# A change to a kernel

A Trainium2 kernel in raw Bass. Each change is traced through the code before it is run; then its result is given, and at the end why.

## The inputs

From the reference program:

~~~python
kernel_name = 'mk_sandwich_d1_jaxref_r4_a9b903'
_drawn_inputs = setup_inputs
def setup_inputs(seed: int=0):
    np.random.seed(seed)
    _w = jnp.asarray
    def _L0_attn_setup():
        import jax, jax.numpy as jnp
        import numpy as np
        N_HEADS = 16
        WINDOW = 64
        GLOBAL_IDX = np.array([0])
        def _global_local_mask(seq_len):
            i = jnp.arange(seq_len)[:, None]
            j = jnp.arange(seq_len)[None, :]
            g = jnp.asarray(GLOBAL_IDX)
            row_global = jnp.isin(jnp.arange(seq_len), g)
            allowed = (jnp.abs(i - j) <= WINDOW) | row_global[:, None] | row_global[None, :]
            return allowed
        key = jax.random.key(seed)
        ks = jax.random.split(key, 9)
        B, S, D = (1, 512, 256)
        w = 0.02
        return {'x': jax.random.normal(ks[0], (B, S, D), jnp.float32), 'Wq': jax.random.normal(ks[1], (D, D), jnp.float32) * w, 'bq': jnp.zeros((D,), jnp.float32), 'Wk': jax.random.normal(ks[2], (D, D), jnp.float32) * w, 'bk': jnp.zeros((D,), jnp.float32), 'Wv': jax.random.normal(ks[3], (D, D), jnp.float32) * w, 'bv': jnp.zeros((D,), jnp.float32), 'Wo': jax.random.normal(ks[4], (D, D), jnp.float32) * w, 'bo': jnp.zeros((D,), jnp.float32)}
    _L0_attn_in = _L0_attn_setup()
    def _L0_ffn_setup():
        import jax, jax.numpy as jnp
        import numpy as np
        B, N, D = (4, 512, 256)
        SPARSITY = 0.01
        key = jax.random.key(seed)
        k1, k2, k3 = jax.random.split(key, 3)
        x = jax.random.normal(k1, (B, N, D), dtype=jnp.float32)
        spatial = jax.random.normal(k2, (D, D), dtype=jnp.float32) * 0.02
        freq = jnp.fft.fft(spatial, axis=-1)
        k = int(D * SPARSITY)
        mag = jnp.abs(freq)
        kth = jax.lax.top_k(mag, k)[0][:, -1:]
        w_sparse = jnp.where(mag >= kth, freq, 0.0 + 0j)
        bias = jax.random.normal(k3, (D,), dtype=jnp.float32) * 0.01
        return {'x': x, 'w_freq_real': jnp.real(w_sparse).astype(jnp.float32), 'w_freq_imag': jnp.imag(w_sparse).astype(jnp.float32), 'bias': bias}
    _L0_ffn_in = _L0_ffn_setup()
    _d = {'L0_attn_x': _L0_attn_in['x'], 'L0_attn_Wq': _L0_attn_in['Wq'], 'L0_attn_bq': _L0_attn_in['bq'], 'L0_attn_Wk': _L0_attn_in['Wk'], 'L0_attn_bk': _L0_attn_in['bk'], 'L0_attn_Wv': _L0_attn_in['Wv'], 'L0_attn_bv': _L0_attn_in['bv'], 'L0_attn_Wo': _L0_attn_in['Wo'], 'L0_attn_bo': _L0_attn_in['bo'], 'L0_ffn_w_freq_real': _L0_ffn_in['w_freq_real'], 'L0_ffn_w_freq_imag': _L0_ffn_in['w_freq_imag'], 'L0_ffn_bias': _L0_ffn_in['bias']}
    _x0 = _d['L0_attn_x']
    _d['L0_attn_x'] = jax.random.normal(jax.random.fold_in(jax.random.key(seed), 1), (1, 4096, 256), dtype=_x0.dtype)
    del _x0
    return _d
def setup_inputs(seed=0):
    import zlib
    import numpy as np
    out = dict(_drawn_inputs(seed))
    spreads = {'L0_attn_bq': (0.0, 0.8),
     'L0_attn_bk': (0.0, 0.8),
     'L0_attn_bv': (0.0, 0.1),
     'L0_attn_bo': (0.0, 0.1)}
    factors = {'L0_attn_Wq': 7.05, 'L0_attn_Wk': 6.71, 'L0_ffn_bias': 7.063}
    for name, (base, spread) in spreads.items():
        noise = np.random.default_rng([zlib.crc32(name.encode()), seed]).standard_normal(out[name].shape)
        drawn = base * np.exp(spread * noise) if base else spread * noise
        out[name] = jnp.asarray(drawn.astype(out[name].dtype))
    for name, factor in factors.items():
        out[name] = (out[name] * factor).astype(out[name].dtype)
    return out
~~~

## The kernel

This version passes the check below. Parts that the changes do not touch are left out, as marked.

~~~python
from contextlib import ExitStack
import numpy as np
import concourse.bass as bass
from concourse import mybir
F32 = mybir.dt.float32
BF16 = mybir.dt.bfloat16
ALU = mybir.AluOpType
ACT = mybir.ActivationFunctionType
AX = mybir.AxisListType
S, D, H = 4096, 256, 16
DH = D // H
DV = DH + 1
WIN = 64
P = 128
EPS = 1e-5
NEG = -1e30
SCALE = DH ** -0.5
DC = D // P
NT = S // P
# ... lines 20 to 22 left out
B1 = C1 // P
C2 = 256
NF = S // C2
BF = C2 // P
KF = C2 + 2 * WIN
RING = 4
BODY = RING * BF
# ... lines 30 to 58 left out
S_Z3 = 25
S_RES = 26
S_OUT = 28
Q0_MAX = 17
Q0_ALL_MAX = 18
Q0_LESS = 19
Q0_EXP = 20
Q0_PV = 34
Q0_OWN = 35
Q0_SUM = 36
Q0_DIV = 37
assert Q0_DIV < NG * BODY + S_T2
def build(nc, x, Wq, bq, Wk, bk, Wv, bv, Wo, bo, w_re, w_im, ff_bias, ident_d, ident_b_d, mask_d, krows_d,
          cos_d, sin_d,
          nsin_d, own_head_d, out):
    q_parts = nc.dram_tensor("q_parts", [NF, 3, D, C2], BF16, kind="Internal").ap()
    k_parts = nc.dram_tensor("k_parts", [3, D, SP_], BF16, kind="Internal").ap()
    ident_b_d, mask_d, krows_d = (table.bitcast(BF16) for table in (ident_b_d, mask_d, krows_d))
    v_rows = nc.dram_tensor("v_rows", [SP_, H * DV], F32, kind="Internal").ap()
    ctx = ExitStack()
    with ctx:
        def sb(name, shape, dt=F32):
            return ctx.enter_context(nc.sbuf_tensor(name, shape, dt))
        def sem(name):
            return ctx.enter_context(nc.semaphore(name))
# ... lines 84 to 93 stand in the diff
        q_st = sb("q_st", [P, RING, H, C2], BF16)
        k_st = sb("k_st", [P, RING, H, KF], BF16)
        frame_in = [sem(f"frame_in{i}") for i in range(RING)]
        qk_out = [sem(f"qk_out{i}") for i in range(4)]
        v_out = [sem(f"v_out{i}") for i in range(2)]
        minus_half = sb("minus_half", [P, B1])
        psA = ctx.enter_context(nc.psum_tensor("psA", [P, 2, 512], F32))
        psB = [ctx.enter_context(nc.psum_tensor(f"psB{i}", [P, 512], F32)) for i in range(2)]
        psV = ctx.enter_context(nc.psum_tensor("psV", [P, 512], F32))
        psT = ctx.enter_context(nc.psum_tensor("psT", [P, 512], F32))
        psX = ctx.enter_context(nc.psum_tensor("psX", [P, 512], F32))
        psY = ctx.enter_context(nc.psum_tensor("psY", [P, 512], F32))
        first_scores = sb("first_scores", [P, NT, 2, H])
        e0 = sb("e0", [P, NT, 32])
        ones = sb("ones", [P, P])
        own_head = sb("own_head", [P, H])
        b = dict(locals())
        with ExitStack() as own:
            stage1(nc, own, b)
        with ExitStack() as own:
            stage2(nc, own, b)
def stage1_stored(eng, b):
    for w in range(2):
        eng.wait_ge(b["v_out"][w], 16 * (N1 // 2 + 1))
    for w in range(4):
        eng.wait_ge(b["qk_out"][w], OUTS[w % 2] * (N1 // 2 + 1))
def load_frame(sp, b, f, r):
    q_src = b["q_parts"][bass.ds(f, 1)].rearrange("a t (d h) n -> (a t) d (h n)", h=H)
    k_src = b["k_parts"][:, :, bass.ds(f * C2, KF)].rearrange("t (d h) n -> (t d) h n", h=H)
    for row, count, t in ((0, 3, 0), (3, 2, 1), (5, 1, 2)):
        sp.dma_start(b["q_st"][DH * row:DH * (row + count), r, :, :].rearrange("p h n -> p (h n)"),
                     q_src[t:t + 1].broadcast_to([count, DH, H * C2])).then_inc(b["frame_in"][r], 16)
    for row, count in ((0, 3), (3, 2), (5, 1)):
        sp.dma_start(b["k_st"][DH * row:DH * (row + count), r, :, :], k_src[0:DH * count]).then_inc(b["frame_in"][r], 16)
    sp.dma_start(b["k_st"][R_PAD:R_MAX + 2, r, :, :],
                 b["krows_d"][:, bass.ds(f * C2, KF)].rearrange("r (a n) -> r a n", a=1)
                 .broadcast_to([3, H, KF])).then_inc(b["frame_in"][r], 16)
def stage1(nc, own, b):
    def sb(name, shape, dt=F32):
        return own.enter_context(nc.sbuf_tensor(name, shape, dt))
    part = sb("part", [P, 2, 2, 3, DC, C1], BF16)
    vrow = sb("vrow", [P, 2, B1, H, DV])
    xc = sb("xc", [P, 2, B1, D])
    hc = sb("hc", [P, 2, B1, D])
    hT = sb("hT", [P, 2, DC, C1])
    full = sb("full", [P, 2, DC, C1])
    left = sb("left", [P, 2, 2, DC, C1])
    w_plain = sb("w_plain", [P, 2, DC + 1, D])
    h0 = full[:, 1, 0, 0:DC * P].rearrange("p (c n) -> p c n", c=DC)
    spare = left[:, 1].rearrange("p w o n -> p (w o n)")
    row0 = spare[:, 0:2 * D].rearrange("p (i n) -> p i n", i=2)
    prod = spare[:, 2 * D:2 * D + 2 * (DC + 1) * D].rearrange("p (i c n) -> p i c n", i=2, c=DC + 1)
    w_first = sb("w_first", [P, DC + 1, 2, H])
    zb = sb("zb", [P, 3 * DC * WIN], BF16)
    zf = sb("zf", [WIN, H * DV])
    st1 = sb("st1", [P, B1, 6])
    mv1 = sb("mv1", [P, B1, 2])
# ... lines 151 to 167 stand in the diff
        eng.wait_ge(s[name], n + CREDIT.get(name, 0))
    def apart(eng):
        eng.sem_inc(s["passed"], 1)
    def chunks(eng, body):
        with eng.Fori(0, PAIRS - 1) as i:
            for par in range(2):
                body(i * 2 + par, par, i, False)
        for par in range(2):
            body(N1 - 2 + par, par, PAIRS - 1, True)
    @block.sync
    def _(sp):
        for w in range(4):
            sp.sem_inc(qk_out[w], OUTS[w % 2])
        for w in range(2):
            sp.sem_inc(v_out[w], 16)
        for name, n in CREDIT.items():
            sp.sem_inc(s[name], n)
        def load(c, par):
            after(sp, "h_done", c - 1)
            sp.dma_start(xc[:, par, :, :],
                         b["x"][0, bass.ds(c * C1, C1), :].rearrange("(j p) d -> p j d", p=P)).then_inc(x_in[par], 16)
        def body(c, par, use, last):
            if not last:
                load(c + 2, par)
            elif par == 0:
                for f in (0, 1):
                    load_frame(sp, b, f, f)
            after(sp, "part3_done", c * 2 + 1)
            for i in range(C1 // C2):
                sp.dma_start(b["q_parts"][bass.ds(c * (C1 // C2) + i, 1)].rearrange("a t (o p) n -> p (a t o) n", p=P),
                             part[:, par, 0, :, :, i * C2:(i + 1) * C2].rearrange("p t o n -> p (t o) n"))\
                    .then_inc(qk_out[2 * par], 16)
# ... lines 200 to 206 stand in the diff
            sp.dma_start(dst, src).then_inc(s[signal], 16)
        rows = "(c p) n -> p c n"
        for name, src in (("wre", "w_re"), ("cosm", "cos_d"), ("nsin", "nsin_d"), ("wim", "w_im"), ("sinm", "sin_d")):
            fetch(b[name][:, :, :], b[src].rearrange(rows, p=P), "im_in" if name in ("wim", "sinm") else "re_in")
            if name == "cosm":
                load(0, 0)
        fetch(b["ident"][:, :], b["ident_d"], "ident_in")
        for i, name in enumerate(("bq", "bk")):
            for c in range(DC):
                sp.dma_start(b["bqk"][:, i, c:c + 1], b[name].rearrange("(h d) -> d h", d=DH)[c * DH // DC:(c + 1) * DH // DC],
# ... lines 217 to 224 stand in the diff
        fetch(b["wo"][:, :, :], b["Wo"].rearrange(rows, p=P), "consts_in")
        for dst, src in (("bo_all", "bo"), ("bf_all", "ff_bias")):
            fetch(b[dst][:, :], b[src].rearrange("(a n) -> a n", a=1).broadcast_to([P, D]), "consts_in")
        fetch(b["ident_b"][:, :], b["ident_b_d"], "consts_in")
        fetch(b["own_head"][:, :], b["own_head_d"], "consts_in")
        for i in range(2):
            fetch(b["mask_b"][:, i * 2 * WIN:(i + 1) * 2 * WIN], b["mask_d"], "consts_in")
        fetch(b["q_st"][R_PAD:R_PAD + 1, :, :, :].rearrange("p r h n -> p (r h) n"),
              b["krows_d"][1:2, 0:C2].rearrange("r (a n) -> r a n", a=1).broadcast_to([1, RING * H, C2]), "consts_in")
        sp.wait_ge(s["zeros_set"], 2)
        for at in (0, WIN + S):
            fetch(b["k_parts"][:, :, at:at + WIN].rearrange("t (c p) n -> p (t c) n", p=P),
                  zb[:, :].rearrange("p (t n) -> p t n", n=WIN), "pads_out")
            fetch(b["v_rows"][at:at + WIN, :], zf[:, :], "pads_out")
        sp.wait_ge(s["pads_out"], 16 * 4)
        chunks(sp, body)
        sp.wait_ge(s["consts_in"], 16 * 8)
    @block.vector
    def _(dve):
        def norm(c, par, use):
            dve.wait_ge(x_in[par], use * 16 + 16)
            for j in range(B1):
                nc.vector.bn_stats(st1[:, j, :], xc[:, par, j, :]).then_inc(s["stats_done"], 1)
            for j in range(B1):
                after(dve, "stats_done", c * B1 + j + 1)
                apart(dve)
                nc.vector.bn_aggr(mv1[:, j, :], st1[:, j, :]).then_inc(s["aggr_done"], 1)
            after(dve, "aggr_done", c * B1 + B1)
            nc.vector.tensor_scalar(ve1[:, :], mv1[:, :, 1], EPS, None, ALU.add).then_inc(s["var_done"], 1)
            after(dve, "rstd_done", c + 1)
            after(dve, "turned", c - 1)
            for j in range(B1):
                op = nc.vector.tensor_scalar(hc[:, par, j, :], xc[:, par, j, :], mv1[:, j, 0:1], rs1[:, j:j + 1],
                                             ALU.subtract, ALU.mult)
            op.then_inc(s["h_done"], 1)
            after(dve, "h_done", c + 1)
        def body(c, par, use, last):
            if not (last and par == 1):
                norm(c + 1, 1 - par, use + par)
            for w in range(2):
                after(dve, "part1_done", c * 2 + w + 1)
                after(dve, "part3_done", c * 2 + w - 3)
                nc.vector.tensor_tensor(left[:, par, w], full[:, w], part[:, par, w, 0], ALU.subtract)\
# ... lines 268 to 286 stand in the diff
        for i, dst in enumerate((b["grT"], b["giT"])):
            dve.wait_ge(s["g_done"], i + 1)
            for o in range(DC):
                nc.vector.tensor_copy(dst[:, o, :], psG[i][o][:, 0:D]).then_inc(s["g_copied"], 1)
        dve.wait_ge(s["rows_in"], 32)
# ... lines 292 to 298 stand in the diff
            nc.vector.tensor_tensor(prod[:, i], w_plain[:, i],
                                    row0[:, i, :].rearrange("p (a n) -> p a n", a=1).broadcast_to([P, DC + 1, D]), ALU.mult)\
                .then_inc(s["prod_done"], 1)
        for i in range(2):
            dve.wait_ge(s["prod_done"], i + 1)
# ... lines 304 to 311 stand in the diff
    @block.gpsimd
    def _(pool):
        def rstd(c):
            after(pool, "var_done", c + 1)
            nc.gpsimd.tensor_tensor(rs1[:, :], ve1[:, :], b["minus_half"][:, :], ALU.pow).then_inc(s["rstd_done"], 1)
        def body(c, par, use, last):
            if not (last and par == 1):
                rstd(c + 1)
            for w in range(2):
                after(pool, "part2_done", c * 2 + w + 1)
                nc.gpsimd.tensor_tensor(part[:, par, w, 2], left[:, par, w], part[:, par, w, 1], ALU.subtract)\
                    .then_inc(s["part3_done"], 1)
        nc.gpsimd.memset(b["minus_half"][:, :], -0.5).then_inc(s["half_set"], 1)
        nc.gpsimd.memset(zb[:, :], 0.0).then_inc(s["zeros_set"], 1)
        nc.gpsimd.memset(zf[:, :], 0.0).then_inc(s["zeros_set"], 1)
        ones = vrow[:, :, :, :, DH:DV].rearrange("p a j h d -> p (a j h) d")
        nc.gpsimd.memset(ones, 1.0).then_inc(s["ones_set"], 1)
        pool.wait_ge(s["half_set"], 1)
        rstd(0)
        chunks(pool, body)
    @block.scalar
# ... lines 333 to 339 stand in the diff
                act.wait_ge(s["qk_done"], c * 2 + w + 1)
                after(act, "left_done", c * 2 + w - 1)
                act.wait_ge(qk_out[2 * par + w], OUTS[w] * use + OUTS[w])
                for o in range(DC):
                    for dst in (full[:, w, o, :], part[:, par, w, 0, o, :]):
                        op = nc.scalar.activation(dst, psQK[w][o][:, :], ACT.Identity, bias=b["bqk"][:, w, o:o + 1],
                                                  scale=(SCALE, 1.0)[w])
# ... lines 347 to 352 stand in the diff
                nc.scalar.copy(dst[:, c, :].rearrange("p (e h) -> p e h", h=H),
                               w_plain[:, i, c, :].rearrange("p (h e) -> p e h", h=H)).then_inc(s["ordered"], 1)
        hT_copy(0, 0)
        after(act, "hT_copied", 1)
        nc.scalar.copy(h0[:, :, :], hT[:, 0, :, 0:1].broadcast_to([P, DC, P])).then_inc(s["h0_set"], 1)
        act.wait_ge(s["bias_set"], 1)
        act.wait_ge(s["bias_in"], 64)
        chunks(act, body)
    @block.tensor
    def _(pe):
        def turn(c, par):
            after(pe, "h_done", c + 1)
            after(pe, "hT_copied", c)
            for j in range(B1):
                for d in range(DC):
                    op = nc.tensor.transpose(b["psA"][:, d, j * P:(j + 1) * P], hc[:, par, j, d * P:(d + 1) * P],
                                             b["ident"][:, :])
            op.then_inc(s["turned"], 1)
        def body(c, par, use, last):
            after(pe, "hT_copied", c + 1)
# ... lines 373 to 379 stand in the diff
                                              start=(d == 0), stop=(d == DC - 1))
                op.then_inc(s["qk_done"], 1)
# ... lines 382 to 400 stand in the diff
            pe.wait_ge(s[signal], 16 * count)
            for g in range(2):
                for o in range(DC):
                    for c in range(DC):
                        mm = nc.tensor.matmul(psG[g][o][:, 0:D], w[:, c, o * P:(o + 1) * P], factors[g][:, c, :],
                                              start=(i + c == 0), stop=(i == 1 and c == DC - 1))
                if i == 1:
                    mm.then_inc(s["g_done"], 1)
        pe.wait_ge(s["ident_in"], 16)
        turn(0, 0)
        pe.wait_ge(s["ordered"], 2 * DC)
        pe.wait_ge(s["wv_in"], 32)
        pe.wait_ge(s["g_copied"], 2 * DC)
# ... lines 414 to 420 stand in the diff
    def sb(name, shape, dt=F32):
        return own.enter_context(nc.sbuf_tensor(name, shape, dt))
    q_st, k_st, frame_in = b["q_st"], b["k_st"], b["frame_in"]
    prob = sb("prob", [P, NG, 4, 2, P])
    x1 = sb("x1", [P, 4, D])
    att = sb("att", [P, 2, D])
    z1 = sb("z1", [P, 2, D])
    h2 = sb("h2", [P, 2, D])
    yff = sb("yff", [P, 2, D])
    z3 = sb("z3", [P, 2, D])
    res = sb("res", [P, 2, D])
    oslot = sb("oslot", [P, NG, P])
    v_st = sb("v_st", [P, RING, BF + 1, H, DV])
    v0_all = sb("v0_all", [P, H, DV])
    nmax = sb("nmax", [P, 2, BF, H])
    gsc = sb("gsc", [P, 2, BF, H])
    ngsc = sb("ngsc", [P, BF, H])
    nshift = sb("nshift", [P, BF, H])
    hilo = sb("hilo", [P, 2, BF, 2, H], BF16)
    shift = sb("shift", [P, BF, H])
    earg = sb("earg", [P, 2, BF, H])
    eglob = sb("eglob", [P, RING, BF, H])
    shiftT = sb("shiftT", [2 * H, 2, C2], BF16)
    gpart = sb("gpart", [P, 2, H, DV])
    osum = sb("osum", [P, 2, H, DV])
# ... lines 446 to 457 left out
    TILES = -(-NT // 3)
    v_all = [k_st[:, r, :, :].rearrange("p h n -> p (h n)").bitcast(F32)[:, 0:min(TILES, NT - r * TILES) * H * DV]
# ... lines 460 to 463 left out
    s = {n: own.enter_context(nc.semaphore(n)) for n in (
# ... lines 465 to 470 left out
        "exp_done",
        "sel_done",
        "pv_done",
        "ov_done",
        "t1_done",
        "gp_done",
        "osum_done",
        "rden_done", "on_done",
        "t2_done",
        "e2_done",
        "wo_done",
        "att_read",
        "x1_done",
        "t3_done",
        "e3_done",
        "ff_done",
        "ff_read",
        "res_done",
        "m_done",
        "m_set",
        "q0_max",
        "q0_all_max",
        "q0_less",
        "q0_exp",
        "q0_pv",
# ... lines 496 to 502 stand in the diff
    v_in = [own.enter_context(nc.semaphore(f"v_in{i}")) for i in range(RING)]
    x_in = [own.enter_context(nc.semaphore(f"xblock_in{i}")) for i in range(4)]
    shift_in = [own.enter_context(nc.semaphore(f"shift_in{i}")) for i in range(2)]
    out_st = [own.enter_context(nc.semaphore(f"out_st{i}")) for i in range(2)]
    v0_in = own.enter_context(nc.semaphore("v0_in"))
    block = own.enter_context(nc.Block())
    BODIES = NT // BODY
    SLOTS = NG * BODY
    def after(eng, name, n):
        eng.wait_ge(s[name], n + CREDIT.get(name, 0))
    def apart(eng):
        eng.sem_inc(s["passed"], 1)
    def bodies(eng, step):
        for slot in range(SLOTS):
            step(slot, 0, True, False)
        with eng.Fori(1, BODIES - 1) as i:
            for slot in range(SLOTS):
                step(slot, i, False, False)
        for slot in range(SLOTS + S_OUT + 1):
            step(slot, BODIES - 1, False, True)
    def main(slot):
        return divmod(slot, NG) if slot < SLOTS else None
    def at(slot, offset, first, last):
        k, rest = divmod(slot - offset, NG)
# ... lines 527 to 534 left out
    def residuals(eng, compute, slot, i, first, last):
        base = i * BODY
        if (k := at(slot, S_X1, first, last)) is not None:
# ... lines 538 to 543 left out
            compute.tensor_tensor(x1[:, k % 4, :], z1[:, p, :], xin[:, k % 4, :], ALU.add).then_inc(s["x1_done"], 1)
        if (k := at(slot, S_RES, first, last)) is not None:
# ... lines 546 to 550 left out
            compute.tensor_tensor(res[:, p, :], z3[:, p, :], x1[:, k % 4, :], ALU.add).then_inc(s["res_done"], 1)
    @block.sync
    def _(sp):
# ... lines 554 to 558 left out
        def load_v(f, r):
            sp.dma_start(v_st[:, r, :, :, :].rearrange("p t h d -> p t (h d)"),
                         b["v_rows"][bass.ds(f * C2, (BF + 1) * P), :].rearrange("(t p) n -> p t n", p=P))\
                .then_inc(v_in[r], 16)
        def load_x(n, k):
            sp.dma_start(xin[:, k % 4, :], b["x"][0, bass.ds(n * P, P), :]).then_inc(x_in[k % 4], 16)
# ... lines 565 to 569 left out
        def step(slot, i, first, last):
# ... lines 571 to 582 left out
            elif k in (1, 3, 5) and last:
                r = k // BF
                after(sp, "b_done", 8 * (base + k) + 8)
                sp.dma_start(v_all[r].rearrange("p (t n) -> p t n", n=H * DV),
                             b["v_rows"][WIN + r * TILES * P:WIN + min(NT, (r + 1) * TILES) * P, :].rearrange("(t p) n -> p t n", p=P))\
                    .then_inc(s["v_all_in"], 16)
# ... lines 589 to 593 left out
            if k is not None:
                after(sp, "res_done", base + k + 1)
                if k < BODY:
                    sp.dma_start(b["out"][0, bass.ds((base + k) * P, P), :], res[:, k % 2, :]).then_inc(out_st[k % 2], 16)
                else:
                    sp.dma_start(b["out"][0, 0:1, :], res[0:1, k % 2, :]).then_inc(out_st[k % 2], 16)
        sp.dma_start(v0_all[:, :, :].rearrange("p h d -> p (h d)"),
                     b["v_rows"][WIN:WIN + 1, :].broadcast_to([P, H * DV])).then_inc(v0_in, 16)
# ... lines 602 to 609 left out
        sp.wait_ge(out_st[0], 16 * (NT // 2 + 2))
        sp.wait_ge(out_st[1], 16 * (NT // 2 + 1))
    @block.tensor
    def _(pe):
        def maxima(i, km, u):
            m, use, bank = i * BODY + km, i + km // BODY, u % 2
            r, j = km // BF % RING, km % BF
            after(pe, "a_read", 8 * m + u - 1)
            if u == 0:
                pe.wait_ge(frame_in[r], 16 * FRAME_DMAS * (use + 1))
# ... lines 620 to 640 left out
        def scores(n, k, u):
            r, j = k // BF % RING, k % BF
            after(pe, "exp_done", 8 * n + u - 1)
            for hh in range(2):
                for t in range(2):
                    c = (hh * 2 + t) * P
                    op = nc.tensor.matmul(b["psB"][u % 2][:, c:c + P],
# ... lines 648 to 650 left out
        def values(n, k, g):
# ... lines 652 to 655 left out
            for t in range(2):
                for hq in range(4):
                    op = nc.tensor.matmul(b["psV"][32 * hq:32 * hq + DV, g * P:g * P + P], v_st[:, r, j + t, 4 * g + hq, :],
                                          prob[:, g, hq, t, :], start=(t == 0), stop=(t == 1), skip_group_check=True)
            op.then_inc(s["pv_done"], 1)
        def step(slot, i, first, last):
            base = i * BODY
            if main(slot):
# ... lines 664 to 667 left out
                elif k == LEAD and g == 2:
                    after(pe, "a_read", 8 * NT)
# ... lines 670 to 696 left out
            if (k := at(slot, S_T1, first, last)) is not None:
# ... lines 698 to 700 left out
                for g in range(NG):
                    op = nc.tensor.transpose(b["psT"][:, g * P:g * P + P], oslot[:, g, :], b["ident"][:, :])
# ... lines 703 to 711 left out
            if last and slot == Q0_PV:
                after(pe, "a_read", 8 * NT)
                pe.wait_ge(s["q0_exp"], 1)
                pe.wait_ge(s["v_all_in"], 16 * 3)
                for t in range(NT):
                    q = t % 4
                    op = nc.tensor.matmul(b["psA"][32 * q:32 * q + 32, 0, 0:H * DV], b["e0"][:, t, :],
                                          v_all[t // TILES][:, t % TILES * H * DV:(t % TILES + 1) * H * DV],
                                          start=(t < 4), stop=(t + 4 >= NT), skip_group_check=True)
# ... lines 721 to 726 left out
                                 start=True, stop=True).then_inc(s["q0_sum"], 1)
            if (k := at(slot, S_WO, first, last)) is not None:
                n = base + k
                after(pe, "e2_done", n + 1)
                after(pe, "att_read", n)
                after(pe, "ff_read", base + before(k, S_WO, S_FF, last))
                for c in range(DC):
                    op = nc.tensor.matmul(b["psY"][:, 0:D], oT[:, c, :], b["wo"][:, c, :], start=(c == 0), stop=(c == DC - 1))
                op.then_inc(s["wo_done"], 1)
        terms = [(o, i, c) for o in range(DC) for i in range(2) for c in range(DC)]
        for m in range(LEAD):
            for u in range(2 * NG):
                maxima(0, m, u)
                if m == 0:
                    o, i, c = terms[u]
                    g, f = ((b["grT"], b["cosm"]), (b["giT"], b["nsin"]))[i]
                    mm = nc.tensor.matmul(b["psX"][:, o * D:(o + 1) * D], g[:, c, o * P:(o + 1) * P], f[:, c, :],
                                          start=(i + c == 0), stop=(i == 1 and c == DC - 1))
            if m == 0:
                mm.then_inc(s["m_done"], 1)
        pe.wait_ge(s["m_set"], 1)
        bodies(pe, step)
    @block.vector
    def _(dve):
        def take_maxima(i, km, u):
# ... lines 752 to 759 stand in the diff
                                    in_=b["psA"][:, bank, 0:2 * AW].rearrange("p (h k) -> p h k", h=2),
                                    axis=AX.X, op=ALU.max, negate=True).then_inc(s["a_read"], 1)
        def copy_shifts(i, km):
            kf = km // BF - 1
            dve.wait_ge(shift_in[kf % 2], (i * (RING // 2) + kf // 2 + 1) * 32)
            return nc.vector.tensor_copy(shiftT[:, kf % 2, :], b["psA"][0:2 * H, 1, 2 * AW:512].bitcast(BF16))\
                .then_inc(s["shT_done"], 1)
        def find_shifts(i, km):
            f, fp = i * RING + km // BF, km // BF % 2
            after(dve, "a_read", 8 * (i * BODY + km) + 8)
            nc.vector.tensor_scalar(ngsc[:, :, :], gsc[:, fp], -1.0, None, ALU.mult).then_inc(s["shift_step"], 1)
            after(dve, "shift_step", 6 * f + 1)
            nc.vector.tensor_tensor(nshift[:, :, :], nmax[:, fp], ngsc[:, :, :], ALU.min).then_inc(s["shift_step"], 1)
            after(dve, "shift_step", 6 * f + 2)
            nc.vector.tensor_copy(hilo[:, fp, :, 0, :], nshift[:, :, :]).then_inc(s["shift_step"], 1)
            after(dve, "shift_step", 6 * f + 3)
            nc.vector.tensor_tensor(hilo[:, fp, :, 1, :], nshift[:, :, :], hilo[:, fp, :, 0, :], ALU.subtract)\
                .then_inc(s["shift_step"], 1)
            after(dve, "shift_step", 6 * f + 4)
            nc.vector.tensor_tensor(shift[:, :, :], hilo[:, fp, :, 0, :], hilo[:, fp, :, 1, :], ALU.add)\
                .then_inc(s["shift_step"], 1)
            after(dve, "shift_step", 6 * f + 5)
            after(dve, "eg_done", f - 1)
            nc.vector.tensor_tensor(earg[:, fp], gsc[:, fp], shift[:, :, :], ALU.add).then_inc(s["shift_step"], 1)
        def statistics(*norms):
            for n, k, which, rows in norms:
                nc.vector.bn_stats(st[:, which, k % 2, :], rows).then_inc(s["stat_done", which], 1)
            for n, k, which, rows in norms:
# ... lines 788 to 790 left out
            for n, k, which, rows in norms:
                after(dve, ("aggr_done", which), n + 1)
                nc.vector.tensor_scalar(ve[:, which, k % 2:k % 2 + 1], mv[:, which, k % 2, 1:2], EPS, None, ALU.add)\
                    .then_inc(s["var_done", which], 1)
        def normalise(n, k, which, dst, rows):
            p = k % 2
            after(dve, ("rstd_done", which), n + 1)
            nc.vector.tensor_scalar(dst, rows, mv[:, which, p, 0:1], rs[:, which, p:p + 1], ALU.subtract, ALU.mult)\
                .then_inc(s["z_done", which], 1)
        def step(slot, i, first, last):
            base = i * BODY
            if main(slot):
                k, g = main(slot)
                if ahead(k, last):
                    take_maxima(i, k + LEAD, 2 * g)
                    take_maxima(i, k + LEAD, 2 * g + 1)
                elif k == LEAD and g == 2:
                    after(dve, "a_done", 8 * NT + 1)
                    copy_shifts(i, k + LEAD)
                if g == 0 and (k - 1 + LEAD) % BF == BF - 1 and not (first and k == 0) and (k == 0 or ahead(k - 1, last)):
                    find_shifts(i, k - 1 + LEAD)
            if (k := at(slot, S_DIV, first, last)) is not None:
                n, p = base + k, k % 2
                after(dve, "t1_done", n + 1)
                after(dve, "gp_done", n + 1)
                nc.vector.tensor_tensor(osum[:, p], b["psT"][:, :].rearrange("p (h d) -> p h d", h=H)[:, :, 0:DV],
                                        gpart[:, p], ALU.add).then_inc(s["osum_done"], 1)
                after(dve, "osum_done", n + 1)
                nc.vector.reciprocal(rden[:, p, :], osum[:, p, :, DH]).then_inc(s["rden_done"], 1)
                after(dve, "rden_done", n + 1)
                nc.vector.tensor_tensor(on[:, p, :].rearrange("p (h d) -> p h d", h=H), osum[:, p, :, 0:DH],
# ... lines 822 to 827 stand in the diff
                dve.wait_ge(s["q0_all_max"], 1)
                nc.vector.tensor_tensor(b["first_scores"][:, :, 1, :], b["first_scores"][:, :, 1, :],
                                        all_max[:, :].rearrange("p (a h) -> p a h", a=1).broadcast_to([P, NT, H]),
                                        ALU.subtract).then_inc(s["q0_less"], 1)
            if last and slot == Q0_OWN:
                dve.wait_ge(s["q0_pv"], 1)
                nc.vector.tensor_tensor(q0_own[:, :, :], b["psA"][:, 0, 0:H * DV].rearrange("p (h d) -> p h d", h=H),
                                        b["own_head"][:, :].rearrange("p (h a) -> p h a", a=1).broadcast_to([P, H, DV]),
                                        ALU.mult).then_inc(s["q0_own"], 1)
            if last and slot == Q0_DIV:
                p = 0
                dve.wait_ge(s["q0_sum"], 1)
                sums = b["psA"][:, 1, 0:H * DV].rearrange("p (h d) -> p h d", h=H)
                after(dve, "on_done", NT)
                nc.vector.reciprocal(rden[:, p, :], sums[:, :, DH]).then_inc(s["rden_done"], 1)
                after(dve, "rden_done", NT + 1)
                nc.vector.tensor_tensor(on[:, p, :].rearrange("p (h d) -> p h d", h=H), sums[:, :, 0:DH],
                                        rden[:, p, :].rearrange("p (h a) -> p h a", a=1).broadcast_to([P, H, DH]),
                                        ALU.mult).then_inc(s["on_done"], 1)
            norms = []
            if (k := at(slot, S_ST3, first, last)) is not None:
                n, p = base + k, k % 2
                after(dve, "ff_done", n + 1)
                after(dve, ("z_done", 2), n - 1)
                nc.vector.tensor_tensor(yff[:, p, :], b["psY"][:, D:2 * D], b["bf_all"][:, :], ALU.add).then_inc(s["ff_read"], 1)
                norms.append((n, k, 2, yff[:, p, :]))
            if (k := at(slot, S_ST1, first, last)) is not None:
# ... lines 855 to 857 left out
                nc.vector.tensor_tensor(att[:, p, :], b["psY"][:, 0:D], b["bo_all"][:, :], ALU.add).then_inc(s["att_read"], 1)
# ... lines 859 to 863 left out
            for n, k, which, rows in norms:
# ... lines 865 to 876 left out
        nc.vector.memset(b["psV"][:, :], 0.0)
# ... lines 878 to 885 left out
    def _(act):
# ... lines 887 to 890 left out
        def step(slot, i, first, last):
            base = i * BODY
            if main(slot):
                k, g = main(slot)
                n = base + k
                for u in (2 * g, 2 * g + 1):
# ... lines 897 to 899 left out
                    nc.scalar.activation(prob[:, g, 2 * (u % 2):2 * (u % 2) + 2, :, :].rearrange("p h t n -> p (h t n)"),
                                         b["psB"][u % 2][:, :], ACT.Exp).then_inc(s["exp_done"], 1)
            if (k := at(slot, S_OV, first, last)) is not None and k % BF == BF - 1 and (k < 0 or ahead(k, last)):
                key0(i * RING + (k + LEAD) // BF, (k + LEAD) // BF)
            if (k := at(slot, S_OV, first, last)) is not None:
# ... lines 905 to 907 left out
                nc.scalar.copy(oslot[:, :, :].rearrange("p g n -> p (g n)"), b["psV"][:, :]).then_inc(s["ov_done"], 1)
            if last and slot == Q0_EXP:
                act.wait_ge(s["q0_less"], 1)
                act.wait_ge(s["q0_set"], 1)
                nc.scalar.activation(b["e0"][:, :, 0:H], b["first_scores"][:, :, 1, :], ACT.Exp).then_inc(s["q0_exp"], 1)
            if (k := at(slot, S_T3, first, last)) is not None:
# ... lines 914 to 916 left out
                nc.scalar.copy(h2T[:, :, :].rearrange("p c n -> p (c n)"), b["psX"][:, D:2 * D]).then_inc(s["e3_done"], 1)
            if (k := at(slot, S_T2, first, last)) is not None:
# ... lines 919 to 921 left out
                nc.scalar.copy(oT[:, :, :].rearrange("p c n -> p (c n)"), b["psX"][:, 0:D]).then_inc(s["e2_done"], 1)
# ... lines 923 to 931 left out
    def _(pool):
# ... lines 933 to 937 left out
        def step(slot, i, first, last):
# ... lines 939 to 942 left out
            if last and slot == Q0_ALL_MAX:
                pool.wait_ge(s["q0_max"], 1)
                nc.gpsimd.partition_all_reduce(all_max[:, :], tile_max[:, :], P, bass.bass_isa.ReduceOp.max)\
# ... lines 946 to 948 left out
            if (k := at(slot, S_T1, first, last)) is not None:
# ... lines 950 to 952 left out
                nc.gpsimd.tensor_tensor(
                    gpart[:, p], v0_all[:, :, :],
                    eglob[:, k // BF % RING, k % BF, :].rearrange("p (h a) -> p h a", a=1).broadcast_to([P, H, DV]),
                    ALU.mult).then_inc(s["gp_done"], 1)
# ... lines 957 to 1002 left out
~~~

## The check

Each version is built for the chip and then run in the instruction-level simulator with its race detector on. The run must end, and the outputs must be finite and agree with the reference within bounds. A version can fail by a data race, a semaphore race, a deadlock, NaN or inf, wrong values, a read of memory that it has not written, or a refusal by the build. The simulator fills memory that was never written with NaN and refuses most reads of bytes that still belong to an earlier tile.

## Change 1, to the kernel above

~~~diff
--- before.py
+++ after.py
@@ -84,10 +84,12 @@
         ident = sb("ident", [P, P])
         ident_b = sb("ident_b", [P, P], BF16)
         mask_b = sb("mask_b", [P, 4 * WIN], BF16)
-        wq, wk, wv, wo = (sb(n, [P, DC, D]) for n in ("wq", "wk", "wv", "wo"))
+        wq, wk, wo = (sb(n, [P, DC, D]) for n in ("wq", "wk", "wo"))
+        wv = sb("wv", [P, DC, D + 2 * H])
+        first_bias = sb("first_bias", [P, 2, H])
         mff = sb("mff", [P, DC, D])
         bqk = sb("bqk", [P, 2, DC])
-        bv2 = sb("bv2", [P, 2, D])
+        bv_all = sb("bv_all", [P, D])
         bo_all, bf_all = (sb(n, [P, D]) for n in ("bo_all", "bf_all"))
         wre, wim, cosm, sinm, nsin, grT, giT = (
             sb(n, [P, DC, D]) for n in ("wre", "wim", "cosm", "sinm", "nsin", "grT", "giT"))
@@ -151,17 +153,17 @@
     ve1 = sb("ve1", [P, B1])
     rs1 = sb("rs1", [P, B1])
     CREDIT = {"h_done": 2, "turned": 2, "hT_copied": 1, "part1_done": 2, "left_done": 2,
-              "part3_done": 4, "v_done": 4, "v_copied": 2, "gs_read": 1}
+              "part3_done": 4, "v_done": 8, "v_copied": 4, "gs_copied": 4}
     s = {n: own.enter_context(nc.semaphore(n)) for n in (
         "stats_done", "aggr_done", "var_done", "rstd_done", "h_done", "turned", "hT_copied", "qk_done",
-        "v_done", "part1_done", "left_done", "part2_done", "part3_done", "v_copied", "ones_set", "zeros_set", "half_set", "bias_set", "ordered", "h0_set", "rows_done", "row0_set", "prod_done", "first_sum", "first_set", "gs_done",
-        "gs_read", "rows_in", "g_done", "g_copied",
+        "v_done", "part1_done", "left_done", "part2_done", "part3_done", "v_copied", "ones_set", "zeros_set", "half_set", "bias_set", "ordered", "h0_set", "rows_done", "row0_set", "prod_done", "first_sum", "first_set",
+        "gs_copied", "rows_in", "g_done", "g_copied",
         "ident_in", "re_in", "im_in", "weights_in", "bias_in", "wv_in", "consts_in", "pads_out", "passed")}
     x_in = [own.enter_context(nc.semaphore(f"x_in{i}")) for i in range(2)]
     qk_out, v_out = b["qk_out"], b["v_out"]
     psQK = [[b["psB"][0], b["psB"][1]], [b["psX"], b["psY"]]]
     psG = [[b["psV"], b["psT"]], [b["psX"], b["psY"]]]
-    psVV = [b["psV"], b["psT"]]
+    psVV = [b["psB"][0], b["psB"][1], b["psV"], b["psT"]]
     block = own.enter_context(nc.Block())
     PAIRS = N1 // 2
     def after(eng, name, n):
@@ -200,7 +202,7 @@
             after(sp, "part3_done", c * 2 + 2)
             sp.dma_start(b["k_parts"][:, :, bass.ds(c * C1 + WIN, C1)].rearrange("t (o p) n -> p (t o) n", p=P),
                          part[:, par, 1, :, :, :].rearrange("p t o n -> p (t o) n")).then_inc(qk_out[2 * par + 1], 16)
-            after(sp, "v_copied", c * 2 + 2)
+            after(sp, "v_copied", c * B1 + B1)
             sp.dma_start(b["v_rows"][bass.ds(c * C1 + WIN, C1), :].rearrange("(j p) n -> p j n", p=P),
                          vrow[:, par, :, :, :].rearrange("p j h d -> p j (h d)")).then_inc(v_out[par], 16)
         def fetch(dst, src, signal):
@@ -217,8 +219,8 @@
                              allow_slow_non_contiguous=True).then_inc(s["bias_in"], 16)
         for i, src in enumerate(("Wq", "Wk")):
             fetch(w_plain[:, i, 0:DC, :], b[src].rearrange(rows, p=P), "weights_in")
-        fetch(b["wv"][:, :, :], b["Wv"].rearrange(rows, p=P), "wv_in")
-        fetch(b["bv2"][:, :, :], b["bv"].rearrange("(a c n) -> a c n", a=1, c=1).broadcast_to([P, 2, D]), "wv_in")
+        fetch(b["wv"][:, :, 0:D], b["Wv"].rearrange(rows, p=P), "wv_in")
+        fetch(b["bv_all"][:, :], b["bv"].rearrange("(a n) -> a n", a=1).broadcast_to([P, D]), "wv_in")
         for i, src in enumerate(("bq", "bk")):
             fetch(w_plain[:, i, DC, :], b[src].rearrange("(a n) -> a n", a=1).broadcast_to([P, D]), "rows_in")
         load(1, 1)
@@ -268,19 +270,13 @@
                     .then_inc(s["left_done"], 1)
                 after(dve, "left_done", c * 2 + w + 1)
                 nc.vector.tensor_copy(part[:, par, w, 1], left[:, par, w]).then_inc(s["part2_done"], 1)
-            after(dve, "gs_done", c + 1)
-            nc.vector.tensor_tensor(
-                b["first_scores"][:, bass.ds(c * B1, B1), :, :].rearrange("p j a h -> p j (a h)"),
-                psQK[0][0][:, 0:B1 * 2 * H].rearrange("p (j n) -> p j n", j=B1),
-                w_first[:, DC:DC + 1, :, :].rearrange("p c a h -> p c (a h)").broadcast_to([P, B1, 2 * H]), ALU.add)\
-                .then_inc(s["gs_read"], 1)
-            dve.wait_ge(v_out[par], 16 * use + 16)
-            for half in range(2):
-                after(dve, "v_done", c * 2 + half + 1)
-                nc.vector.tensor_tensor(
-                    vrow[:, par, 2 * half:2 * half + 2, :, 0:DH].rearrange("p j h d -> p (j h) d"),
-                    psVV[half][:, :].rearrange("p (g d) -> p g d", d=DH),
-                    b["bv2"][:, :, :].rearrange("p j (h d) -> p (j h) d", d=DH), ALU.add).then_inc(s["v_copied"], 1)
+                if w == 0:
+                    dve.wait_ge(v_out[par], 16 * use + 16)
+                for t in (2 * w, 2 * w + 1):
+                    after(dve, "v_done", c * B1 + t + 1)
+                    nc.vector.tensor_tensor(
+                        vrow[:, par, t, :, 0:DH], psVV[t][:, 0:D].rearrange("p (h d) -> p h d", d=DH),
+                        b["bv_all"][:, :].rearrange("p (h d) -> p h d", d=DH), ALU.add).then_inc(s["v_copied"], 1)
         norm(0, 0, 0)
         dve.wait_ge(s["bias_in"], 64)
         nc.vector.tensor_scalar(b["bqk"][:, 0, :], b["bqk"][:, 0, :], SCALE, None, ALU.mult).then_inc(s["bias_set"], 1)
@@ -292,7 +288,7 @@
         dve.wait_ge(s["weights_in"], 32)
         for i in range(2):
             dve.wait_ge(s["rows_done"], i + 1)
-            nc.vector.tensor_tensor(row0[:, i, :], psVV[i][:, 0:D], w_plain[:, 1 - i, DC, :], ALU.add)\
+            nc.vector.tensor_tensor(row0[:, i, :], psVV[2 + i][:, 0:D], w_plain[:, 1 - i, DC, :], ALU.add)\
                 .then_inc(s["row0_set"], 1)
         for i in range(2):
             dve.wait_ge(s["row0_set"], i + 1)
@@ -304,8 +300,10 @@
             nc.vector.tensor_reduce(out=w_first[:, :, i, :], in_=prod[:, i].rearrange("p c (h e) -> p c h e", h=H),
                                     axis=AX.X, op=ALU.add).then_inc(s["first_sum"], 1)
         dve.wait_ge(s["first_sum"], 2)
-        nc.vector.tensor_scalar(w_first[:, :, :, :], w_first[:, :, :, :], SCALE, None, ALU.mult).then_inc(s["first_set"], 1)
-        dve.wait_ge(s["first_set"], 1)
+        dve.wait_ge(s["wv_in"], 32)
+        nc.vector.tensor_scalar(b["wv"][:, :, D:], w_first[:, 0:DC].rearrange("p c a h -> p c (a h)"), SCALE, None, ALU.mult)\
+            .then_inc(s["first_set"], 1)
+        nc.vector.tensor_scalar(b["first_bias"][:, :, :], w_first[:, DC], SCALE, None, ALU.mult).then_inc(s["first_set"], 1)
         dve.wait_ge(s["wv_in"], 32)
         dve.wait_ge(s["ones_set"], 1)
         chunks(dve, body)
@@ -333,7 +331,7 @@
     def _(act):
         def hT_copy(c, par):
             after(act, "turned", c + 1)
-            after(act, "v_done", c * 2 - 2)
+            after(act, "v_done", (c - 1) * B1)
             nc.scalar.copy(hT[:, par, :, :], b["psA"][:, :, :]).then_inc(s["hT_copied"], 1)
         def body(c, par, use, last):
             for w in range(2):
@@ -347,6 +345,10 @@
                 op.then_inc(s["part1_done"], 1)
             if not (last and par == 1):
                 hT_copy(c + 1, 1 - par)
+            for t in range(B1):
+                after(act, "v_copied", c * B1 + t + 1)
+                nc.scalar.copy(b["first_scores"][:, bass.ds(c * B1 + t, 1), :, :].rearrange("p j a h -> p (j a h)"),
+                               psVV[t][:, D:D + 2 * H]).then_inc(s["gs_copied"], 1)
         act.wait_ge(s["weights_in"], 32)
         for i, dst in enumerate((b["wq"], b["wk"])):
             for c in range(DC):
@@ -373,7 +375,8 @@
             for w, weight in enumerate((b["wq"], b["wk"])):
                 after(pe, "part1_done", c * 2 + w - 1)
                 if w == 0:
-                    after(pe, "gs_read", c)
+                    for name in ("v_copied", "gs_copied"):
+                        after(pe, name, (c - 1) * B1 + 2)
                 for o in range(DC):
                     for d in range(DC):
                         op = nc.tensor.matmul(psQK[w][o][:, :], weight[:, d, o * P:(o + 1) * P], hT[:, par, d, :],
@@ -382,19 +385,14 @@
             if not (last and par == 1):
                 turn(c + 1, 1 - par)
             after(pe, "part1_done", c * 2 + 1)
-            pe.wait_ge(s["first_set"], 1)
+            pe.wait_ge(s["first_set"], 2)
             for t in range(B1):
+                if t >= 2:
+                    for name in ("v_copied", "gs_copied"):
+                        after(pe, name, (c - 1) * B1 + t + 1)
                 for d in range(DC):
-                    op = nc.tensor.matmul(psQK[0][0][:, t * 2 * H:(t + 1) * 2 * H], hT[:, par, d, t * P:(t + 1) * P],
-                                          w_first[:, d, :, :].rearrange("p a h -> p (a h)"), start=(d == 0), stop=(d == DC - 1))
-            op.then_inc(s["gs_done"], 1)
-            for half in range(2):
-                after(pe, "v_copied", c * 2 + half - 1)
-                for j in range(2):
-                    t = half * 2 + j
-                    for d in range(DC):
-                        op = nc.tensor.matmul(psVV[half][:, j * D:(j + 1) * D], hT[:, par, d, t * P:(t + 1) * P],
-                                              b["wv"][:, d, :], start=(d == 0), stop=(d == DC - 1))
+                    op = nc.tensor.matmul(psVV[t][:, 0:D + 2 * H], hT[:, par, d, t * P:(t + 1) * P], b["wv"][:, d, :],
+                                          start=(d == 0), stop=(d == DC - 1))
                 op.then_inc(s["v_done"], 1)
         wre, wim, cosm, sinm, nsin = (b[n] for n in ("wre", "wim", "cosm", "sinm", "nsin"))
         for i, (signal, count, w, factors) in enumerate((("re_in", 3, wre, (cosm, nsin)), ("im_in", 2, wim, (sinm, cosm)))):
@@ -414,7 +412,7 @@
         pe.wait_ge(s["h0_set"], 1)
         for i in range(2):
             for d in range(DC):
-                op = nc.tensor.matmul(psVV[i][:, 0:D], h0[:, d, :], w_plain[:, 1 - i, d, :], start=(d == 0), stop=(d == DC - 1))
+                op = nc.tensor.matmul(psVV[2 + i][:, 0:D], h0[:, d, :], w_plain[:, 1 - i, d, :], start=(d == 0), stop=(d == DC - 1))
             op.then_inc(s["rows_done"], 1)
         chunks(pe, body)
 def stage2(nc, own, b):
@@ -496,7 +494,7 @@
         "q0_own",
         "q0_sum",
         "q0_set",
-        "v_all_in", "passed")}
+        "q0_scores", "v_all_in", "passed")}
     for n in ("stat_done", "aggr_done", "var_done", "rstd_done", "z_done"):
         for which in range(3):
             s[n, which] = own.enter_context(nc.semaphore(f"{n}{which}"))
@@ -752,8 +750,8 @@
             m, j, fp, bank = i * BODY + km, km % BF, km // BF % 2, u % 2
             after(dve, "a_done", 8 * m + u + 1)
             if u == 0:
-                nc.vector.tensor_copy(gsc[:, fp, j, :],
-                                      b["first_scores"][:, bass.ds(m, 1), 0, :].rearrange("p a h -> p (a h)"))
+                nc.vector.tensor_tensor(gsc[:, fp, j, :], b["first_scores"][:, bass.ds(m, 1), 0, :].rearrange("p a h -> p (a h)"),
+                                        b["first_bias"][:, 0, :], ALU.add)
             if u == 5 and km % BF == 0 and km > 0:
                 copy_shifts(i, km)
             nc.vector.tensor_reduce(out=nmax[:, fp, j, 2 * u:2 * u + 2],
@@ -822,6 +820,10 @@
                                         rden[:, p, :].rearrange("p (h a) -> p h a", a=1).broadcast_to([P, H, DH]),
                                         ALU.mult).then_inc(s["on_done"], 1)
             if last and slot == Q0_MAX:
+                nc.vector.tensor_tensor(b["first_scores"][:, :, 1, :], b["first_scores"][:, :, 1, :],
+                                        b["first_bias"][:, 1:2, :].broadcast_to([P, NT, H]), ALU.add)\
+                    .then_inc(s["q0_scores"], 1)
+                dve.wait_ge(s["q0_scores"], 1)
                 nc.vector.tensor_reduce(out=tile_max[:, :], in_=b["first_scores"][:, :, 1, :].rearrange("p t h -> p h t"),
                                         axis=AX.X, op=ALU.max).then_inc(s["q0_max"], 1)
             if last and slot == Q0_LESS:
~~~

### Trace

1. Hunks in diff order.
 - Allocations: `wv` widens to [P, 2, 288], `first_bias` [P, 2, 16] is new, and `bv2` becomes `bv_all` [P, 256].
 - Stage-1 semaphores: credits `v_done` 8, `v_copied` 4, `gs_copied` 4; `gs_done` and `gs_read` go. `psVV` becomes psB0, psB1, psV, psT.
 - SP: the v store waits `v_copied` at c*4+4; the fetches of `wv` and `bv` change shape.
 - DVE body: the score add goes; four V adds of one tile each move into the `w` loop.
 - DVE prologue: row sums read `psVV[2 + i]`; the scaled `w_first` goes into `wv[:, :, D:]` and `first_bias`; `first_set` reaches 2.
 - ACT: the `hT_copy` wait is rescaled; four copies to `first_scores` are added per chunk.
 - PE: the waits before Q change; V and score columns share one 288-column matmul pair per tile; row sums go to `psVV[2 + i]`.
 - Stage 2: `q0_scores` is new, `gsc` becomes an add, and a bias add precedes the `Q0_MAX` reduction.

2. Space and shapes. `wv` grows by 2*32*4 = 256 bytes, `first_bias` adds 128, and `bv_all` saves 1024, so the total shrinks. The V output `psVV[t][:, 0:D + 2 * H]` is 288 fp32, 1152 bytes of a 2 KiB bank, within the one-bank limit. `vrow[:, par, t, :, 0:DH]` is [P, 16, 16], as are both its inputs. `w_first[:, 0:DC]` flattened is [P, 2, 32], the shape of `wv[:, :, D:]`. The ACT copy moves 32 elements to `[:, ds(c*4+t, 1), :, :]`, also 1*2*16. DVE and ACT may read PSUM, and each new DVE add takes at most one PSUM input.

3. Do the appended columns mean the same scores? `w_first[:, :, i, :]` flattens as (a h), so column D + a*16 + h holds the product for a, h. The copy unpacks into `first_scores[..., a, h]` in the same order. SCALE multiplies both weights and bias. The bias that was added at once is now added later: half 0 in `gsc` with `first_bias[:, 0, :]`, half 1 at `Q0_MAX` with `first_bias[:, 1:2, :]`. Row DC of `w_plain` is broadcast over partitions, and `h0` repeats one column, so `first_bias` is equal on every partition. The printed readers of `first_scores` are these two adds and what follows the second. Values agree.

4. Who writes `wv` before PE reads it? DMA writes columns 0:256, with `pe.wait_ge(s["wv_in"], 32)`. DVE writes 256:288, and PE waits `first_set` at 2 before its first V matmul. The two DVE ops each increment once, and both follow `first_sum` 2. Row sums read `w_plain`, not `wv`. `row0` and `prod` lie in `left[:, 1]`, first rewritten by DVE in chunk 1; `prod`'s last reader is covered by `first_sum`. Dropping the wait on `first_set` in DVE leaves no DVE reader of those results in stage 1.

5. Banks psB0 and psB1 now serve Q and V tiles 0, 1. Chunk 0: Q is written, ACT evacuates it (`part1_done` 1), and PE waits `after(pe, "part1_done", c * 2 + 1)` before V tile 0. DVE reads columns 0:256 after `v_done` 1, increments `v_copied`, and ACT reads 256:288 only after `after(act, "v_copied", c * B1 + t + 1)`. So DVE and ACT do not meet in one bank, a case the Trainium skill's PSUM page counts as a collision even for two reads. Chunk 1's Q waits `v_copied` and `gs_copied` at a real 0*4+2 = 2: both tiles by both engines. For chunk 7 the count is 26, tiles 0 and 1 of chunk 6. Ordered.

6. Banks psV and psT. In chunk c tile 2 waits both counts at (c-1)*4+3 and tile 3 at (c-1)*4+4, which is precisely the previous chunk's reader of that bank. For chunk 0 the thresholds with credit are 3 and 4, met by credit 4. The earlier users are `psG`, released by `g_copied`, and the row sums, whose DVE reads precede `first_set`. While PE writes tile t+1, readers of tile t sit in another bank.

7. Is `hT` freed correctly? `hT_copy(c)` waits a real (c-1)*4, which means chunks 0 to c-2 are complete. With c = 0 the threshold is 4 and with c = 1 it is 8, both met by the credit of 8. With c = 2 it is 12: chunk 0's four tiles, the last user of `hT[:, 0]`. Q and K matmuls precede those on the in-order PE.

8. Can credits and real increments be confused? The first ACT increment of `gs_copied` follows DVE's `v_copied`, which follows PE's V matmul, and PE had already waited `gs_copied` at 2, which only SP's increment could meet. `v_copied` is ordered likewise by PE's wait. For `v_done`, ACT's first `hT_copy` waits 4 from SP before PE can produce anything. No wait is open to two sources.

9. Does moving V adds into DVE's `w` loop close a cycle? In chunk c DVE does norm(c+1), left w = 0, then waits V tiles 0, 1. PE needs Q, K, `turn(c+1)` and `part1_done` 2c+1; `turn` needs `h_done` c+2, already produced. ACT's `part1` w = 1 needs `left_done` up to 2c, the previous chunk. ACT's `hT_copy(c+1)` needs the turn, which PE issues before V. ACT then sits on `v_copied` of chunk c; DVE's w = 1 needs `part1_done` 2c+2, issued before that. PE tiles 2, 3 need only chunk c-1's copies. K of chunk c+1 waits `part1_done` 2c+2, also earlier.

 `dve.wait_ge(v_out[par], ...)` needs SP's store of chunk c-2, which waits `v_copied` (c-2)*4+4, complete by then. Pool needs `part2_done` and `var_done`, both from earlier DVE work. In the last chunk norm, turn and `hT_copy` are skipped together. No cycle.

10. Stage handover: `first_scores` is now written by ACT and read by DVE in stage 2. What orders that? `stage1_stored` covers only stores. The unchanged code shows that the block boundary must order engines: stage 2's PE writes psX at `m == 0` with printed waits only on `a_read` credit and `frame_in`, while stage 1's last K evacuation of psX by ACT has no PE wait. Stage 2 also reallocates stage 1's SBUF. Leaving `nc.Block()` therefore has to synchronise the engines, and the same boundary covers ACT's last copies and the later memset of psV.

11. Stage 2. The in-place add at `Q0_MAX` runs once, increments `q0_scores`, and the reduction waits 1, as the VectorE page requires for a read after write on that engine. `Q0_LESS` follows `q0_all_max`, so the reduction is over. The `gsc` add has no increment of its own, but DVE runs it in FIFO order before eight reductions, and `find_shifts` waits `a_read` 8*m+8. Both adds have inputs starting at partition 0, so the quadrant hazard does not arise.

12. Weighing. No fault was found. The riskiest new access is ACT's read of the score columns in a bank shared with Q and V; it is closed by `after(act, "v_copied", c * B1 + t + 1)` before it, and by the paired `v_copied`/`gs_copied` waits on PE after it. The remaining risk is the cross-engine handover of `first_scores`, which rests on the block boundary. The forecast is a pass.

Verdict before the run: it passes the check (chance of passing: 88 in 100).

### Result

The version passed the check.

## Why change 1 passed

A near version failed with a data race:

~~~text
PsumBankConflict: PSUM bank conflict (core 0): Activation READ(psB0) and the earlier DVE READ(psB0) both use PSUM bank 2, partitions 0-31, and nothing orders them: the earlier instruction is DVE instruction #42 and engine Activation is only synchronized with DVE instructions through #39.
Prior Instruction I-363 : DVE TensorTensor wait:S[v_done]>=R[DVE_tmp_360] out=[dt.float32@vrow_set:[[2176, 128], [17, 16], [1, 16]]] in=[dt.float32@psB0_set:[[512, 128], [1, 256]], dt.float32@bv_all_set:[[256, 128], [1, 256]]] op=AluOpType.add  update:S[v_copied]++1
[cut]
~~~

From that version to this one:

~~~diff
--- before.py
+++ after.py
@@ -347,5 +347,5 @@
                 hT_copy(c + 1, 1 - par)
             for t in range(B1):
-                after(act, "v_done", c * B1 + t + 1)
+                after(act, "v_copied", c * B1 + t + 1)
                 nc.scalar.copy(b["first_scores"][:, bass.ds(c * B1 + t, 1), :, :].rearrange("p j a h -> p (j a h)"),
                                psVV[t][:, D:D + 2 * H]).then_inc(s["gs_copied"], 1)
~~~

The riskiest place is the shared PSUM bank. `psVV[t][:, 0:D + 2 * H]` puts a tile's V columns and its 32 score columns in one bank. DVE then reads columns 0:256 for `vrow`, and ACT reads columns 256:288 for `first_scores`.

The near version let both readers start on `v_done`. That orders each after PE but not against the other. Its message names the pair: the earlier DVE read of psB0, I-363 (wait on `v_done`, update `v_copied`), and an Activation read of psB0, both in bank 2, partitions 0-31. The Activation instruction is not printed; the one line that differs shows it to be the copy from `psVV[t][:, D:D + 2 * H]`, since ACT's other reads of psB0 in stage 1 follow Q matmuls for which PE waits on `v_copied`. The passing version makes that copy wait on `after(act, "v_copied", c * B1 + t + 1)`, the semaphore that I-363 increments, so ACT reads tile t only after DVE has finished it.

The message applies the rule that the Trainium skill's PSUM page states: two engines may not use one bank and quadrant at once, two reads and disjoint columns included. The page reports measured ScalarE-read with VectorE-read collisions on trn2, so message and page agree.

Before PE next writes a bank that held a V tile of the previous chunk, it waits on both `v_copied` and `gs_copied` for that tile, so the new ACT reader is covered there too. Nothing here was run on a chip.

The trace in hindsight. Step 5 decided it: it saw that DVE and ACT read one bank and closed the pair with the `v_copied` wait, the line that the near version lacks. Recounted: chunk 7's count (7-1)*4+2 = 26, the credit thresholds 3 and 4 in step 6, and 4, 8 and 12 in step 7 all hold. Step 10 rested on inference: the ordering at the end of `nc.Block()` was deduced from the unchanged psX handover, with parts of stage 2 left out. The result shows that the checker found no unordered access there; it does not show the mechanism.

To carry over. When a change packs two results into one PSUM bank and quadrant and gives each its own reading engine, check that one reader waits for the other's completion, not only for the matmul, and that the next writer there is ordered after both.
